# A change to a kernel

A Trainium2 kernel in raw Bass. Each change is traced through the code before it is run; then its result is given, and at the end why.

## The inputs

From the reference program:

~~~python
kernel_name = 'mk_xattn_ffn_d1_seqx_r2_444e0b'
~~~

The reference program's inputs, by name, type and shape:

~~~text
x: float32 [4, 2048, 512]
ctx_512: float32 [4, 77, 256]
L0_xattn_Wq: float32 [512, 512]
L0_xattn_bq: float32 [512]
L0_xattn_Wk: float32 [256, 512]
L0_xattn_bk: float32 [512]
L0_xattn_Wv: float32 [256, 512]
L0_xattn_bv: float32 [512]
L0_xattn_Wo: float32 [512, 512]
L0_xattn_bo: float32 [512]
L0_ffn_gate_w: float32 [8, 512]
L0_ffn_expert_w: float32 [8, 512, 512]
~~~

## The kernel

This version passes the check below. Parts that the changes do not touch are left out, as marked.

~~~python
import math
from contextlib import ExitStack
import concourse.bass as bass
from concourse import mybir
F32, F32R, F16, BF16, I32 = (mybir.dt.float32, mybir.dt.float32r, mybir.dt.float16,
                             mybir.dt.bfloat16, mybir.dt.int32)
ALU = mybir.AluOpType
ACT = mybir.ActivationFunctionType
X = mybir.AxisListType.X
P = 128
B, LQ, DM = 4, 2048, 512
LK, DC = 77, 256
H = 16
DK = DM // H
E = 8
EPS = 1e-5
KT = DM // P
CT = DC // P
HG = P // DK
TPC = 4
CH = TPC * P
NCHUNK = B * LQ // CH
CPB = NCHUNK // B
P_DVE = 2
KR = 3 * DK + 1
VR = 96
VC = DK + 1
NTOK = B * LQ
REGION = NTOK + P
ROW = DM + 3
C_RSTD, C_NMR, C_ID = DM, DM + 1, DM + 2
NTILE = NTOK // P + E
UNROLL = 8
SCALE = 1.0 / float(DK) ** 0.5
TOP = 16384.0
def order(text):
    names = [(w.rstrip("0123456789"), w) for w in text.split()]
    return [(kind, *(int(d) for d in w[len(kind):])) for kind, w in names]
STEPS = order("""
    T0 T1 NM C0 T2 C1 T3 O0 C2 S00 S01 Q0 S02 S03 O1 S10 M00 C3 S11 M01 Q1 S12 PV0 S13 M02 GC M03 M10 S20 S21 M11 M12
    O2 M13 S22 S23 Q2 R S30 S31 PV1 M20 Q3 S32 M21 S33 M22 PV2 M23 O3 M30 GX PV3 M31 M32 M33
""")
VECTOR = order("""
    T0 T1 NM C0 T2 C1 K T3 O0 B0 P00 P01 C2 Q0 O1 M00 B1 L0 C3 M01 L1 P10 P11 L2 Q1 M02 GC M03 L3 M10 M11 H P20 LE P21
    M12 V0 O2 M13 B2 Q2 R V1 M20 SL P30 Q3 M21 M22 M23 V2 P31 O3 M30 B3 GX VE M31 M32 M33 V3
""")
SCALAR = order("""
    T0 T1 C0 T2 C1 T3 S00 S01 C2 Q0 S02 S03 C3 S10 S11 Q1 S12 S13 S20 S21 S22 S23 Q2 X0 S30 S31 Q3 S32 X1 X2 S33 X3
""")
GPSIMD = order("""
    A0 A1 A2 P02 P03 A3 P12 P13 F P22 P23 P32 P33 G D
""")
STEPS_LAST = order("""
    NM C0 C1 C2 C3 O0 S00 S01 O1 S02 S03 O2 S10 S11 GC O3 S12 S13 E00 E01 S20 S21 R PV0 E02 E03 S22 S23 E10 E11
    PV1 S30 S31 E12 E13 S32 S33 E20 E21 PV2 E22 E23 PV3
""")
VECTOR_LAST = order("""
    NM C0 C1 C2 C3 O0 B0 P00 P01 O1 B1 O2 B2 P10 GC H O3 B3 VE P11 E00 E01 P20 R SL V0 E02 E03 P21 E10 E11 V1 P30 E12
    E13 P31 E20 E21 V2 E22 E23 V3
""")
SCALAR_LAST = order("""
    C0 C1 C2 C3 S00 S01 S02 S03 S10 S11 S12 S13 E00 E01 S20 S21 E02 E03 S22 S23 E10 E11 S30 S31 E12 E13 S32 S33
    E20 E21 E22 E23
""")
STEPS_END = order("""
    C0 C1 C2 C3 E30 O0 E31 GC E32 O1 R E33 O2 E40 E41 O3 E42 E43 E50 E51 E52 E53 E60 E61 E62 E63 E70 E71 E72 E73
""")
VECTOR_END = order("""
    C0 C1 C2 C3 E30 O0 B0 E31 GC H E32 O1 B1 R PD SL E33 TA O2 B2 E40 E41 O3 B3 VE TB E42 E43 E50 E51 E52 E53
    E60 E61 E62 E63 E70 E71 E72 E73
""")
SCALAR_END = order("""
    C0 C1 C2 C3 E30 E31 E32 E33 E40 E41 E42 E43 E50 E51 E52 E53 E60 E61 E62 E63 E70 E71 E72 E73
""")
FRONT, CORE, TAIL = {"T", "Q", "M", "GX"}, {"NM", "S", "PV", "P", "V", "K", "A"}, {"C", "O", "GC", "R", "B", "H", "VE", "SL", "G", "D"}
NEXT = {"X", "L", "LE", "F"}
BANKED = {"T", "C", "NM", "Q", "M", "O", "GX", "GC", "R", "E"}
SPLIT = {"T", "C", "Q", "E"}
WB, SB = 4, 2
def steps_of(front, core, tail, new=False, table=STEPS):
    return [s for s in table if (s[0] in FRONT and front) or (s[0] in CORE and core) or (s[0] in TAIL and tail)
            or (s[0] in NEXT and new)]
assert VECTOR.index(("GC",)) < VECTOR.index(("GX",))
assert STEPS[-1] == ("M", KT - 1, TPC - 1)
for _pe, _dve, _act in ((STEPS, VECTOR, SCALAR), (STEPS_LAST, VECTOR_LAST, SCALAR_LAST), (STEPS_END, VECTOR_END, SCALAR_END)):
    for _kinds, _table in ((BANKED, _dve), (SPLIT, _act)):
        assert [s for s in _pe if s[0] in _kinds] == [s for s in _table if s[0] in _kinds]
ENDINGS = {id(STEPS): (STEPS_LAST, STEPS_END), id(VECTOR): (VECTOR_LAST, VECTOR_END),
           id(SCALAR): (SCALAR_LAST, SCALAR_END)}
class Chunk:
    def __init__(self, b, c):
        self.b, self.c = b, c
    def plus(self, k):
        return Chunk(self.b, self.c + k)
    @property
    def static(self):
        return isinstance(self.b, int)
    @property
    def n(self):
        return self.b * CPB + self.c
    @property
    def slot(self):
        return self.c % CPB
    @property
    def batch(self):
        return self.b + self.c // CPB
    def is_(self, k):
        return self.static and self.n == k
    def steps(self, table=STEPS):
        i = self.n if self.static else 1
        if i >= NCHUNK - 1 and id(table) in ENDINGS:
            return ENDINGS[id(table)][i - NCHUNK + 1]
        return steps_of(i < NCHUNK - 1, 0 <= i < NCHUNK, i >= 1, i < NCHUNK - 2, table)
    def number(self, what, kinds):
# ... lines 115 to 117 left out
        k = own.index(what)
        if self.is_(-1):
            return k
        if self.is_(0):
            return first + k
        if self.is_(NCHUNK):
            before = len([s for s in STEPS_LAST if s[0] in kinds])
            return first + second + full * (NCHUNK - 2) + before + k
        return (self.n - 1) * full + (first + second + k)
def build(nc, x, ctx, Wq, bq, Wk, bk, Wv, bv, Wo, bo, gate_w, expert_w, out):
    es = ExitStack()
    sems = {}
    def sb(name, shape, dt=F32, stack=es):
        return stack.enter_context(nc.sbuf_tensor(name, shape, dt))
    def sem(name):
        if name not in sems:
            sems[name] = es.enter_context(nc.semaphore(name))
        return sems[name]
    def wait_alone(eng, name, value):
        eng.wait_ge(sem(name), value)
        eng.sem_inc(sem("waited_alone"))
    def steps(eng, name):
        n = [0]
        def do(ins):
            n[0] += 1
            ins.then_inc(sem(name), 1)
            eng.wait_ge(sem(name), n[0])
        return do
    rows = nc.dram_tensor("rows_by_expert", [E * REGION + 2 * P, ROW], F32)
    rows = rows.ap()
    k_st = nc.dram_tensor("key_stacks", [3 * DK, H, B + 1, LK], F32).ap()
# ... lines 149 to 153 left out
    S_WQ, S_WO, S_G, S_V, S_WG, S_E = range(6)
# ... lines 155 to 163 left out
    slot = sb("slot", [P, 2, TPC], I32)
    attention = ExitStack()
    def sa(name, shape, dt=F32):
        return sb(name, shape, dt, attention)
# ... lines 168 to 177 left out
    bo_rep = sa("bo_rep", [P, DM])
# ... lines 179 to 203 left out
    SLOT = 2 * KT * DM * 2
    def at(name, shape, dt, where, more=0):
        return nc.alloc_sbuf_tensor_at(name, shape, dt, offset=low + place[where] + more)
    def slot_at(name, shape, dt, k, more=0):
        return at(name, shape, dt, "experts", k * SLOT + more)
    xt = [slot_at(f"xt_{c}", [P, TPC, DM], F32, k) for c, k in ((0, 1), (1, 2), (2, 0))]
# ... lines 210 to 217 left out
    def row_factors(m, pool, do):
        par = m.slot % 2
        wait_alone(pool, "ln2_stats", m.n + 1)
        do(nc.gpsimd.tensor_tensor(pay[:, par, :, C_RSTD], ve2[:], pows[:, 0, :], ALU.pow))
        do(nc.gpsimd.tensor_tensor(mv2[:, :, 1], mv2[:, :, 0], pay[:, par, :, C_RSTD], ALU.mult))
        nc.gpsimd.tensor_scalar(pay[:, par, :, C_NMR], mv2[:, :, 1], -1.0, None, ALU.mult)\
            .then_inc(sem("pay_stats"), 1)
    def scatter(m, pool):
        par = m.slot % 2
        wait_alone(pool, "slot_ready", m.n + 1)
        wait_alone(pool, "pay_stats", m.n + 2)
        for t in range(TPC):
            nc.gpsimd.indirect_dma_start(
                out=rows, out_offset=bass.IndirectOffsetOnAxis(ap=slot[:, par, t:t + 1], axis=0),
                in_=pay[:, par, t, :], in_offset=None).then_inc(sem(f"scattered{par}"), 16)
    def load_keys(sp, b):
        sp.dma_start(k_next[0:3 * DK, :, :].bitcast(F32), k_st[:, :, bass.ds(b, 1), :].rearrange("p h a s -> p h (a s)"))\
            .then_inc(sem("keys_in"), 16)
    def build_k(b):
        nc.vector.wait_ge(sem("keys_in"), 16 * (b + 1))
        for j in range(HG):
            src = k_next[0:DK, j:H:HG, :].bitcast(F32)
            ins = nc.vector.tensor_copy(k_cur[j * DK:(j + 1) * DK, :, j * LK:(j + 1) * LK], src)
        ins.then_inc(sem("k_built"), 1)
    def stack_k(tt, b):
        wait_alone(tt, "k_built", b + 1)
        tt.tensor_copy(k_now[0:3 * DK, :, :], k_next[0:3 * DK, :, :].bitcast(F32)).then_inc(sem("stack_built"), 1)
    def copy_v(b):
        for dst, src in zip(v_now, v_all):
            ins = nc.vector.tensor_copy(dst[:], src[:, bass.ds(b, 1), :, :].rearrange("p a h k -> p (a h) k"))
        ins.then_inc(sem("v_built"), 1)
    with ExitStack() as st:
        def sp_(name, shape, dt=F32):
            return sb(name, shape, dt, st)
# ... lines 252 to 257 left out
        BQ, BK, BO, BV = range(4)
# ... lines 259 to 269 left out
        M_CX, M_WV = 6, 7
        onesf = sp_("onesf", [P, P])
        NB = 8
        bank = [st.enter_context(nc.psum_tensor(f"prep{i}", [P, 512], F32)) for i in range(NB)]
# ... lines 274 to 280 left out
        def ready(eng, *u):
            if u in by_dve:
                eng.wait_ge(sem("prep_dve"), by_dve.index(u) + 1)
            else:
                eng.wait_ge(sem("prep_act"), by_act.index(u) + 1)
        @blk.sync
        def _(sp):
            def load(dst, src, name):
                sp.dma_start(dst, src).then_inc(sem(name), 16)
            def by_feature(v):
                return v.rearrange("(t p) -> p t", p=P)
# ... lines 292 to 329 left out
            def reduce_max():
                c0, c1 = reductions.pop(0)
                pool.wait_ge(sem("mx_in"), 3 - len(reductions))
                nc.gpsimd.partition_all_reduce(mx[:, c0:c1], mx[:, c0:c1], P, bass.bass_isa.ReduceOp.max)\
                    .then_inc(sem("mx_out"), 1)
# ... lines 335 to 361 left out
            def sum_of(dst, pairs):
                for n, (a, b_) in enumerate(pairs):
                    ins = nc.tensor.matmul(dst, a, b_, start=n == 0, stop=n == len(pairs) - 1)
                return ins
# ... lines 366 to 415 left out
        def _(act):
# ... lines 417 to 419 left out
            def scaled(dst, src, col):
                act.wait_ge(sem(f"scale{col}"), 1)
                return nc.scalar.activation(dst, src, ACT.Identity, scale=scl[:, col:col + 1])
            def filled(*u):
                act.wait_ge(sem("prep_filled"), uses.index(u) + 1)
                return bank[uses.index(u) % NB]
# ... lines 426 to 459 left out
            for t in range(TPC):
                nc.scalar.activation(xn[:, t, :], xt[0][:, t, :], ACT.Identity, scale=rstd[:, t:t + 1],
                                     bias=nmr[:, t:t + 1]).then_inc(sem("xn_ready"), 1)
        @blk.vector
        def _(dve):
            do = steps(dve, "dve_prep")
            XY = mybir.AxisListType.XY
            def scales(c):
                col = slice(c, c + 1)
                do(nc.vector.tensor_scalar(mx[:, col], mx[:, col], 1e-25, None, ALU.max))
                do(nc.vector.tensor_scalar(inv[:, col].bitcast(I32), mx[:, col].bitcast(I32), 0x7F800000, None,
                                           ALU.bitwise_and))
                do(nc.vector.tensor_scalar(inv[:, col], inv[:, col], 1.0 / TOP, None, ALU.mult))
                do(nc.vector.reciprocal(scl[:, col], inv[:, col]))
                dve.sem_inc(sem(f"scale{c}"))
            def bound(c, a, b, terms):
                do(nc.vector.tensor_tensor(mx[:, c:c + 1], mx[:, a:a + 1], mx[:, b:b + 1], ALU.mult))
                do(nc.vector.tensor_scalar(mx[:, c:c + 1], mx[:, c:c + 1], float(terms), None, ALU.mult))
            def absmax(col, src, rows=P):
                return nc.vector.tensor_reduce(mx[0:rows, col:col + 1], src, XY, ALU.max,
                                               apply_absolute_value=True)
            def lo(dst, src, scale, hi):
                return nc.vector.scalar_tensor_tensor(out=dst, in0=src, scalar=scale, in1=hi, op0=ALU.mult,
                                                      op1=ALU.subtract)
# ... lines 484 to 491 left out
            def after_cx():
                dve.wait_ge(sem("ld_cx"), 16)
                absmax(M_CX, cx[:], LK)
                dve.wait_ge(sem("ld_wv"), 16)
                absmax(M_WV, craw["v"][:]).then_inc(sem("mx_in"), 1)
            def before_k():
                absmax(S_G, gT[:])
            def before_v():
                dve.wait_ge(sem("mx_out"), 1)
                bound(S_V, M_CX, M_WV, DC)
                scales(S_V)
                dve.wait_ge(sem("ld_wo"), 16)
                absmax(S_WO, wraw["o"][:]).then_inc(sem("mx_in"), 1)
            def wq_max():
                dve.wait_ge(sem("ld_wq"), 16)
                absmax(S_WQ, wraw["q"][:]).then_inc(sem("mx_in"), 1)
                dve.wait_ge(sem("mx_out"), 2)
                scales(S_WO)
                scales(S_G)
                bound(S_WG, S_WO, S_G, DM)
                scales(S_WG)
                dve.wait_ge(sem("mx_out"), 3)
                scales(S_WQ)
            def wo_lo():
                dve.wait_ge(sem("wo_hi"), 1)
                lo(wo[1][:], wraw["o"][:], scl[:, S_WO:S_WO + 1], wo[0][:])
            def wq_lo():
                dve.wait_ge(sem("wq_hi"), 1)
                lo(wq[1][:], wraw["q"][:], scl[:, S_WQ:S_WQ + 1], wq[0][:])
            def gate_split():
                do(nc.vector.tensor_scalar(gt[:, :, 0, :], gT[:], scl[:, S_G:S_G + 1], None, ALU.mult))
                lo(gt[:, :, 1, :], gT[:], scl[:, S_G:S_G + 1], gt[:, :, 0, :])
                nc.vector.tensor_scalar(bq_s[:], bvec[:, BQ, :], scl[:, S_WQ:S_WQ + 1], None, ALU.mult)
                nc.vector.tensor_scalar(exp_scale[:], inv[:, S_WQ:S_WQ + 1], SCALE, None, ALU.mult)
                nc.vector.tensor_tensor(inv_y[:], inv[:, S_WO:S_WO + 1], inv[:, S_V:S_V + 1], ALU.mult)
                nc.vector.tensor_tensor(inv_gc[:], inv[:, S_WG:S_WG + 1], inv[:, S_V:S_V + 1], ALU.mult)
            def chunk_0():
                dve.wait_ge(sem("x_in0"), 16)
                for t in range(TPC):
                    last = nc.vector.bn_stats(bst[:, t, :], xt[0][:, t, :])
                do(last)
                for t in range(TPC):
                    last = nc.vector.bn_aggr(mv[:, t, :], bst[:, t, :])
                do(last)
                nc.vector.tensor_scalar(ve[:], mv[:, :, 1], EPS, None, ALU.add).then_inc(sem("ln_stats"), 1)
            jobs = {("cx", 0): after_cx, ("g",): before_k, ("k", KT - 1): before_v, vs[0]: wq_max, vs[1]: gate_split,
                    ("wgT",): chunk_0, ("bo",): wo_lo, vs[3]: wq_lo}
# ... lines 539 to 580 left out
    def load_rows(sp, t, u):
        first = sp.value_load(tab[0:1, 0, bass.ds(t, 1)], min_val=0, max_val=E * REGION)
        sp.dma_start(row[:, u, :], rows[bass.ds(first, P), :]).then_inc(sem(f"row_in{u}"), 16)
    with ExitStack() as st:
# ... lines 585 to 591 left out
        def late(name, shape, dt=F32):
            size = 4 * math.prod(shape[1:])
            used_up[0] += -(-size // 32) * 32
            assert used_up[0] <= 16384 - 576
            return at(name, shape, dt, "q_st", used_up[0] - -(-size // 32) * 32)
# ... lines 597 to 605 left out
        which = late("which", [P, NTILE])
# ... lines 607 to 610 left out
        sbank = [st.enter_context(nc.psum_tensor(f"scoresT{c}", [P, 512], F32)) for c in range(SB)]
        obank = st.enter_context(nc.psum_tensor("pv", [P, TPC, 256], F32))
        wbank = [st.enter_context(nc.psum_tensor(f"work{c}", [P, 512], F32)) for c in range(WB)]
# ... lines 614 to 616 left out
        def use(i, *what):
            return i.number(what, BANKED)
        def bank_of(i, *what):
            j = i if i.static else Chunk(0, 1)
            return wbank[j.number(what, BANKED) % WB]
        def iterations(eng, iteration):
            iteration(Chunk(0, -1))
            iteration(Chunk(0, 0))
            with eng.Fori(0, B - 1) as b:
                for c in range(CPB):
                    iteration(Chunk(b, c + 1))
            for c in range(CPB):
                iteration(Chunk(B - 1, c + 1))
        def has_ln(i):
            return not i.static or i.n + 2 < NCHUNK
        class OwnCount:
            def __init__(self, per):
                self.per, self.before, self.done = per, 0, 0
            def begin(self, i):
                if not i.static:
                    if i.c == 1:
                        self.before += self.done
                    else:
                        assert self.done == self.per, self.done
                    self.base = (i.n - 1) * self.per + self.before
                else:
                    self.before += self.done + (self.per * (CPB * (B - 1) - 1) if i.n == NCHUNK - 3 else 0)
                    self.base = self.before
                self.done = 0
            def value(self):
                return self.base + self.done
        def p_lo(tt, eng, i, g, j):
            wait_alone(eng, "exp_done", H * i.n + g * HG + j + 1 + SB)
            return tt.tensor_tensor(pp[1][0:LK, g % 2, j, :], pf[:, j, :], pp[0][0:LK, g % 2, j, :], ALU.subtract)
        @blk.sync
        def _(sp):
            def pass_expert(e):
                sp.wait_ge(sem("e_summed"), e - 1)
                sp.dma_start(pay[:, e % 2, :, 0:DM], expert_w[e].rearrange("(t p) h -> p t h", p=P))\
                    .then_inc(sem(f"e_pre{e % 2}"), 16)
            def iteration(i):
                if not i.is_(-1) and not i.is_(NCHUNK):
                    sp.wait_ge(sem("work_used"), use(i, "NM") + 1)
                    sp.dma_start(q_st[3 * DK:KR, :, :].bitcast(F32), nmT[:].bitcast(F32))\
                        .then_inc(sem("max_stacked"), 16)
                if i.is_(0):
                    pass_expert(KT)
                    pass_expert(KT + 1)
                if not i.static or 1 <= i.n <= NCHUNK - 3:
                    n = i.plus(2)
                    wait_alone(sp, "work_used", use(i.plus(-1), "O", TPC - 1) + 1)
                    sp.dma_start(xt[n.slot][:],
                                 xv[bass.ds(n.n, 1), :, :, :].rearrange("a p t d -> p (a t) d"))\
                        .then_inc(sem(f"x_in{n.slot}"), 16)
                if i.slot == 0 and 0 <= (i.n if i.static else 1) < NCHUNK:
                    wait_alone(sp, "stack_built", i.batch + 1)
                    load_keys(sp, i.batch + 1)
                for kind, *at in i.steps():
                    if kind == "Q":
                        g, = at
                        if g % 2 and not i.is_(-1):
                            wait_alone(sp, "scores_ready", H * i.n + (g + 1) * HG)
                        if g % 2 or i.static:
                            sp.wait_ge(sem("work_used"), use(i, "Q", g) + 1)
                        for part, half in ((0, 0), (1, 1), (2, 0)) if g % 2 else ():
                            for j in range(HG):
                                sp.dma_start(
                                    q_st[part * DK:(part + 1) * DK, (g - 1) * HG + j:(g + 1) * HG:HG, :].bitcast(F32),
                                    q[half][j * DK:(j + 1) * DK, g - 1:g + 1, :].bitcast(F32))\
                                    .then_inc(sem(f"q_stacked{g // 2}"), 16)
                        if g < 2 and (i.is_(-1) or i.is_(0)):
                            pass_expert((i.n + 1) * KT + g + 2)
                if i.is_(NCHUNK - 1):
                    sp.wait_ge(sem("work_used"), use(i.plus(-1), "M", KT - 1, TPC - 1) + 1)
                    sp.wait_ge(sem("max_stacked"), 16 * NCHUNK)
                    for half in range(2):
                        sp.wait_ge(sem(f"q_stacked{half}"), 16 * 3 * HG * NCHUNK)
                    for e in range(E - 1):
                        sp.dma_start(er[e][:], expert_w[e].rearrange("(t p) h -> p t h", p=P))\
                            .then_inc(sem(f"e_in{e}"), 16)
            iterations(sp, iteration)
            sp.wait_ge(sem("keys_in"), 16 * (B + 1))
            sp.wait_ge(sem("table_ready"), 1)
            sp.wait_ge(sem("padded"), 16 * (E + 1))
            for par in range(2):
                sp.wait_ge(sem(f"scattered{par}"), 16 * TPC * (NCHUNK // 2) + 16)
            for u in range(UNROLL):
                load_rows(sp, u, u)
        @blk.gpsimd
        def _(pool):
            own = OwnCount(4)
            def do(ins):
                own.done += 1
                ins.then_inc(sem("pool_step"), 1)
                wait_alone(pool, "pool_step", own.value())
            def ln(n):
                wait_alone(pool, "ln_stats", n.n + 1)
                if not n.is_(0):
                    wait_alone(pool, "xn_ready", TPC * n.n)
                nc.gpsimd.tensor_tensor(std[:, n.slot % 2, :], ve[:], pows[:, 1, :], ALU.pow)
                do(nc.gpsimd.tensor_tensor(rstd[:], ve[:], pows[:, 0, :], ALU.pow))
                do(nc.gpsimd.tensor_tensor(nmr[:], mv[:, :, 0], rstd[:], ALU.mult))
                nc.gpsimd.tensor_scalar(nmr[:], nmr[:], -1.0, None, ALU.mult).then_inc(sem("factors_ready"), 1)
            def x_plus_bo(i, t):
                if t == 0 and not i.is_(0):
                    wait_alone(pool, "xn_ready", TPC * (i.n + 1))
                nc.gpsimd.tensor_tensor(xt[i.slot][:, t, :], xt[i.slot][:, t, :], bo_rep[:], ALU.add)\
                    .then_inc(sem("x_plus_bo"), 1)
            def iteration(i):
                own.begin(i)
                for kind, *at in i.steps(GPSIMD):
                    if kind == "F":
                        ln(i.plus(2))
                    elif kind == "A":
                        x_plus_bo(i, *at)
                    elif kind == "P":
                        p_lo(nc.gpsimd, pool, i, *at).then_inc(sem("p_lo_pool"), 1)
                        if at == [KT - 1, HG - 1] and i.slot == CPB - 1 and not i.is_(NCHUNK - 1):
                            stack_k(nc.gpsimd, i.plus(1).batch)
                    elif i.is_(NCHUNK):
                        pass
                    elif kind == "G":
                        row_factors(i.plus(-1), pool, do)
                    else:
                        scatter(i.plus(-1), pool)
            spare = rows[E * REGION + P:E * REGION + 2 * P, :]
            for par in range(2):
                nc.gpsimd.dma_start(spare[:, par * 2 * TPC:(par + 1) * 2 * TPC], pows[:].rearrange("p a t -> p (a t)"))\
                    .then_inc(sem(f"scattered{par}"), 16)
            for p_ in pp:
                nc.gpsimd.memset(p_[:], 0.0).then_inc(sem("p_clear"), 1)
            iterations(pool, iteration)
            wait_alone(pool, "scores_ready", H * NCHUNK)
            do = steps(pool, "pool_experts")
            do(nc.gpsimd.iota(region[:], pattern=[[REGION, E]], base=0, channel_multiplier=0,
                              allow_small_or_imprecise_dtypes=True))
            do(nc.gpsimd.iota(row_p[:], pattern=[[0, 1]], base=0, channel_multiplier=1,
                              allow_small_or_imprecise_dtypes=True))
            do(nc.gpsimd.iota(tile[:], pattern=[[1, NTILE]], base=0, channel_multiplier=0,
                              allow_small_or_imprecise_dtypes=True))
            do(nc.gpsimd.memset(zrow[:], 0.0))
            do(nc.gpsimd.memset(zrow[:, C_ID:C_ID + 1].bitcast(I32), 1 << 20))
            pool.nop().then_inc(sem("e_consts"), 1)
            nc.gpsimd.dma_start(rows[E * REGION:E * REGION + P, :], zrow[:]).then_inc(sem("padded"), 16)
            pool.wait_ge(sem("pads_ready"), 1)
            for e in range(E):
                nc.gpsimd.indirect_dma_start(
                    out=rows, out_offset=bass.IndirectOffsetOnAxis(ap=pads[:, e:e + 1], axis=0),
                    in_=zrow[:], in_offset=None).then_inc(sem("padded"), 16)
            last = Chunk(B - 1, CPB - 1)
            row_factors(last, pool, do)
            scatter(last, pool)
            pool.wait_ge(sem("padded"), 16 * (E + 1))
            for par in range(2):
                pool.wait_ge(sem(f"scattered{par}"), 16 * TPC * (NCHUNK // 2) + 16)
        @blk.tensor
        def _(pe):
            HL = ((0, 0), (1, 0), (0, 1))
            def product(dst, a, bm, first=True, final=True):
                for n, (ia, ib) in enumerate(HL):
                    ins = nc.tensor.matmul(dst, a[ia], bm[ib], start=first and n == 0, stop=final and n == 2)
                return ins
            def used(i, *what):
                pe.wait_ge(sem("work_used"), use(i, *what) + 1)
            def transposed(ps, src):
                for k in range(KT):
                    ins = nc.tensor.transpose(ps[:, k * P:(k + 1) * P], src[:, k * P:(k + 1) * P], ident[:])
                return ins
            def scores(i, g, j):
                n = g * HG + j
                if n == 0:
                    pe.wait_ge(sem("max_stacked"), 16 * (i.n + 1))
                if j == 0 and g % 2 == 0:
                    pe.wait_ge(sem(f"q_stacked{g // 2}"), 16 * 3 * HG * (i.n + 1))
                pe.wait_ge(sem("exp_done"), H * i.n + n + 1)
                if n == 0:
                    pe.wait_ge(sem("stack_built"), i.batch + 1)
                nc.tensor.matmul(sbank[n % SB][0:LK, :], k_now[0:KR, n, :], q_st[0:KR, n, :], start=True, stop=True)\
                    .then_inc(sem("scores_ready"), 1)
            def values(i, g):
                G = KT * i.n + g
                if g == 0:
                    pe.wait_ge(sem("v_built"), i.batch + 1)
                pe.wait_ge(sem("p_lo_ready"), P_DVE * (G + 1) + HG)
                pe.wait_ge(sem("p_lo_pool"), (HG - P_DVE) * (G + 1) + HG)
                pe.wait_ge(sem("normalised"), G + 1)
                for t in range(TPC):
# ... lines 804 to 809 left out
            def banked(i, kind, *at):
                k = use(i, kind, *at)
                if not (i.is_(-1) and k < WB):
                    pe.wait_ge(sem("work_used"), k - WB + 1)
                ps = bank_of(i, kind, *at)
                if kind == "T":
                    pe.wait_ge(sem("xn_ready"), i.plus(1).n * TPC + at[0] + 1)
                    return transposed(ps, xn[:, at[0], :])
                if kind == "C":
# ... lines 819 to 884 left out
            def iteration(i):
                for kind, *at in i.steps():
                    if kind == "S":
                        scores(i, *at)
                    elif kind == "PV":
                        values(i, *at)
                    else:
                        banked(i, kind, *at).then_inc(sem("work_filled"), 1)
            iterations(pe, iteration)
        @blk.scalar
        def _(act):
            act.nop().then_inc(sem("exp_done"), SB)
            def normalised_x(n, t):
                if t == 0:
                    act.wait_ge(sem("factors_ready"), n.n + 1)
                nc.scalar.activation(xn[:, t, :], xt[n.slot][:, t, :], ACT.Identity, scale=rstd[:, t:t + 1],
                                     bias=nmr[:, t:t + 1]).then_inc(sem("xn_ready"), 1)
            def sum_expert(n):
                act.wait_ge(sem(f"e_pre{n % 2}"), 16 * (n // 2 + 1))
                w = pay[:, n % 2, :, 0:DM]
                nc.scalar.activation(w, w, ACT.Abs, accum_out=e_sum[:, n:n + 1]).then_inc(sem("e_summed"), 1)
            def iteration(i):
                for kind, *at in i.steps(SCALAR):
                    if kind == "X":
                        act.wait_ge(sem("work_filled"), use(i, "T", *at) + 1)
                        normalised_x(i.plus(2), *at)
                    elif kind in SPLIT:
                        act.wait_ge(sem("work_filled"), use(i, kind, *at) + 1)
                        ps = bank_of(i, kind, *at)
                        if kind == "E":
                            e, k = at
                            if (e, k) == (0, 0):
                                act.wait_ge(sem("e_scale"), 1)
                                act.wait_ge(sem("work_used"), use(i, "O", TPC - 1) + 1)
                            ins = nc.scalar.activation(e_w[:, e, 0, k, :], ps[:, :], ACT.Identity,
                                                       scale=scl[:, S_E:S_E + 1])
                        elif kind == "Q":
                            ins = nc.scalar.activation(q[0][:, at[0], :], ps[:, :], ACT.Identity,
                                                       bias=bq_s[:, at[0]:at[0] + 1])
                        else:
                            dst = (xnT if kind == "T" else cT)[0][:, :, at[0] * P:(at[0] + 1) * P]
                            ins = nc.scalar.activation(dst, ps[:, :].rearrange("p (k n) -> p k n", k=KT), ACT.Copy)
                        ins.then_inc(sem("hi_ready"), 1)
                        if kind == "Q" and (i.is_(-1) or i.is_(0)):
                            sum_expert((i.n + 1) * KT + at[0])
                    elif kind == "S":
                        g, j = at
                        G = KT * i.n + g
                        if j == 0:
                            act.wait_ge(sem("values_ready"), G + 1)
                        if j < P_DVE:
                            act.wait_ge(sem("p_lo_ready"), P_DVE * (G - 1) + j + 1 + HG)
                        else:
                            act.wait_ge(sem("p_lo_pool"), (HG - P_DVE) * (G - 1) + j - P_DVE + 1 + HG)
                        n = g * HG + j
                        if i.is_(0) and n == 0:
                            act.wait_ge(sem("p_clear"), 2)
                        act.wait_ge(sem("scores_ready"), H * i.n + n + 1)
                        nc.scalar.activation(pf[:, j, :], sbank[n % SB][0:LK, :], ACT.Exp, scale=exp_scale[0:LK, :])
                        nc.scalar.activation(pp[0][0:LK, g % 2, j, :], sbank[n % SB][0:LK, :], ACT.Exp,
                                             scale=exp_scale[0:LK, :]).then_inc(sem("exp_done"), 1)
            iterations(act, iteration)
        @blk.vector
        def _(dve):
            own = OwnCount(19)
            def mark(ins):
                own.done += 1
                ins.then_inc(sem("dve_step"), 1)
            def do(ins):
                mark(ins)
                dve.wait_ge(sem("dve_step"), own.value())
# ... lines 956 to 960 left out
            def ln_stats(n, t):
                if t == 0:
                    dve.wait_ge(sem(f"x_in{n.slot}"), 16 * (n.batch + 1))
                ins = nc.vector.bn_stats(bst[:, t, :], xt[n.slot][:, t, :])
                if t == TPC - 1:
                    mark(ins)
            def ln_end(n):
                wait_alone(dve, "dve_step", own.value())
                if not n.is_(0):
                    wait_alone(dve, "factors_ready", n.n)
                for t in range(TPC):
                    ins = nc.vector.bn_aggr(mv[:, t, :], bst[:, t, :])
                do(ins)
                nc.vector.tensor_scalar(ve[:], mv[:, :, 1], EPS, None, ALU.add).then_inc(sem("ln_stats"), 1)
            def ln(n):
                for t in range(TPC):
                    ln_stats(n, t)
                ln_end(n)
            def lo(i, kind, at, *more):
# ... lines 980 to 987 left out
                if kind == "Q":
                    ins = nc.vector.scalar_tensor_tensor(out=q[1][:, at, :], in0=ps[:, :], scalar=bq_s[:, at:at + 1],
                                                         in1=q[0][:, at, :].bitcast(F32), op0=ALU.add,
                                                         op1=ALU.subtract)
                else:
# ... lines 993 to 995 left out
                ins.then_inc(sem("work_used"), 1)
            def normalise(i, g):
                dve.wait_ge(sem("values_ready"), KT * i.n + g + 1 + 2)
                o = obank[:, :, 0:HG * VC].rearrange("p t (j k) -> p t j k", j=HG)
                do(nc.vector.reciprocal(den[:], o[:, :, :, DK]))
                nc.vector.tensor_tensor(cc[:, :, g * P:(g + 1) * P].rearrange("p t (j k) -> p t j k", j=HG),
                                        o[:, :, :, 0:DK], den[:].unsqueeze(3).to_broadcast([P, TPC, HG, DK]), ALU.mult)\
                    .then_inc(sem("normalised"), 1)
            def halves(ps):
                return ps[:, 0:TPC * 2 * E].rearrange("p (t s e) -> p t e s", t=TPC, s=2)
            def by_tile(ps):
                return ps[:, 0:TPC * E].rearrange("p (t e) -> p t e", t=TPC)
            def banked(i, kind, *at):
                dve.wait_ge(sem("work_filled"), use(i, kind, *at) + 1)
                ps = bank_of(i, kind, *at)
                if kind == "M":
                    g, t = at
                    return nc.vector.tensor_reduce(negmax[:, t, g * HG:(g + 1) * HG],
                                                   ps[:, 0:HG * LK].rearrange("p (j s) -> p j s", j=HG), X, ALU.max,
                                                   negate=True)
                if kind == "NM":
                    return nc.vector.tensor_copy(nmT[:], ps[0:H, :])
                if kind == "GX":
                    n = i.plus(1).slot
                    do(nc.vector.tensor_reduce(gx[:, n % 2], halves(ps), X, ALU.add))
                    do(nc.vector.tensor_tensor(gx[:, n % 2], gx[:, n % 2], std[:, n % 2, :].unsqueeze(2)
                                               .to_broadcast([P, TPC, E]), ALU.mult))
                    return nc.vector.scalar_tensor_tensor(out=gx[:, n % 2], in0=gx[:, n % 2], scalar=inv[:, S_G:S_G + 1],
                                                          in1=gate_c[:].unsqueeze(1).to_broadcast([P, TPC, E]),
                                                          op0=ALU.mult, op1=ALU.add)
                m = i.plus(-1)
                par = m.slot % 2
                if kind == "O":
                    t, = at
                    if t == 0:
                        dve.wait_ge(sem(f"scattered{par}"), 16 * TPC * (m.b * (CPB // 2) + m.c // 2) + 16)
                    dve.wait_ge(sem("x_plus_bo"), TPC * m.n + t + 1)
                    return nc.vector.scalar_tensor_tensor(out=pay[:, par, t, 0:DM], in0=ps[:, :], scalar=inv_y[:],
                                                          in1=xt[m.slot][:, t, :], op0=ALU.mult, op1=ALU.add)
                if kind == "GC":
                    do(nc.vector.tensor_reduce(lg[:], halves(ps), X, ALU.add))
                    return nc.vector.scalar_tensor_tensor(out=lg[:], in0=lg[:], scalar=inv_gc[:], in1=gx[:, m.slot % 2],
                                                          op0=ALU.mult, op1=ALU.add)
                do(nc.vector.tensor_tensor(lg[:], by_tile(ps), base[:].unsqueeze(1).to_broadcast([P, TPC, E]),
                                           ALU.add))
                if i.is_(NCHUNK - 3):
                    expert_max(ps)
                if i.is_(NCHUNK - 2):
                    expert_scale(ps)
                return nc.vector.tensor_tensor(base[:], ps[:, TPC * E:(TPC + 1) * E], base[:], ALU.add)
            once = steps(dve, "dve_experts")
            def expert_max(ps):
                once(nc.vector.tensor_reduce(mx_1[:], ps[0:1, P:2 * P], X, ALU.max))
                once(nc.vector.tensor_scalar(mx_1[:], mx_1[:], 1e-25, None, ALU.max))
                once(nc.vector.tensor_scalar(mx_1[:].bitcast(I32), mx_1[:].bitcast(I32), 0x7F800000, None,
                                             ALU.bitwise_and))
                nc.vector.tensor_copy(mx_2[:], mx_1[:]).then_inc(sem("e_max"), 1)
            def expert_scale(ps):
                c = slice(S_E, S_E + 1)
                once(nc.vector.tensor_scalar(inv[:, c], ps[:, P:P + 1], 1.0 / TOP, None, ALU.mult))
                nc.vector.reciprocal(scl[:, c], inv[:, c]).then_inc(sem("e_scale"), 1)
            def pad_rows(i):
                dve.wait_ge(sem("e_consts"), 1)
                dve.wait_ge(sem("work_used"), use(i, "R") + 1)
                once(nc.vector.tensor_scalar(padf[:], base[:], row_p[:], None, ALU.add))
                nc.vector.tensor_copy(pads[:], padf[:]).then_inc(sem("pads_ready"), 1)
            def tiles_of_experts(i):
                once(nc.vector.tensor_tensor(ntf[:], base[:], region[:], ALU.subtract))
                once(nc.vector.tensor_scalar(ntf[:], ntf[:], float(P - 1), None, ALU.add))
                once(nc.vector.tensor_copy(nti[:], ntf[:]))
                once(nc.vector.tensor_scalar(nti[:], nti[:], 7, None, ALU.logical_shift_right))
                once(nc.vector.tensor_copy(ntf[:], nti[:]))
                once(nc.vector.tensor_scalar(jump[:], ntf[:], -float(P), float(REGION), ALU.mult, ALU.add))
                once(nc.vector.tensor_copy(cum[:], ntf[:]))
                for e in range(1, E):
                    once(nc.vector.tensor_tensor(cum[:, e:e + 1], cum[:, e:e + 1], cum[:, e - 1:e], ALU.add))
            def table(i):
                every = [P, NTILE, E]
                once(nc.vector.tensor_tensor(ge[:], tile[:].unsqueeze(2).to_broadcast(every),
                                             cum[:].unsqueeze(1).to_broadcast(every), ALU.is_ge))
                once(nc.vector.tensor_tensor(moved[:], ge[:], jump[:].unsqueeze(1).to_broadcast(every), ALU.mult))
                once(nc.vector.tensor_reduce(which[:], ge[:], X, ALU.add))
                once(nc.vector.tensor_reduce(start[:], moved[:], X, ALU.add))
                once(nc.vector.scalar_tensor_tensor(out=start[:], in0=tile[:], scalar=float(P), in1=start[:],
                                                    op0=ALU.mult, op1=ALU.add))
                once(nc.vector.tensor_scalar(start[:], start[:], float(E * REGION), None, ALU.min))
                once(nc.vector.tensor_scalar(which[:], which[:], float(E - 1), None, ALU.min))
                nc.vector.tensor_copy(tab[:, 0, :], start[:])
                nc.vector.tensor_copy(tab[:, 1, :], which[:]).then_inc(sem("table_ready"), 1)
            def one_hot(i):
                dve.wait_ge(sem("work_used"), use(i, "GC") + 1)
                do(nc.vector.tensor_reduce(lmax[:], lg[:], X, ALU.max))
                do(nc.vector.tensor_tensor(lg[:], lg[:], lmax[:].unsqueeze(2).to_broadcast([P, TPC, E]), ALU.is_ge))
                do(nc.vector.tensor_tensor(lg[:], lg[:], weight8[:].unsqueeze(1).to_broadcast([P, TPC, E]), ALU.mult))
                do(nc.vector.tensor_reduce(lmax[:], lg[:], X, ALU.max))
                nc.vector.tensor_tensor(oh[:], lg[:], lmax[:].unsqueeze(2).to_broadcast([P, TPC, E]), ALU.is_equal)\
                    .then_inc(sem("one_hot"), 1)
            def ln2_stats(i, t):
                dve.wait_ge(sem("work_used"), use(i, "O", t) + 1)
                ins = nc.vector.bn_stats(bst2[:, t, :], pay[:, i.plus(-1).slot % 2, t, 0:DM])
                if t == TPC - 1:
                    mark(ins)
            def ln2_end(i):
                wait_alone(dve, "dve_step", own.value())
                wait_alone(dve, "pay_stats", i.n)
                for t in range(TPC):
                    ins = nc.vector.bn_aggr(mv2[:, t, :], bst2[:, t, :])
                do(ins)
                nc.vector.tensor_scalar(ve2[:], mv2[:, :, 1], EPS, None, ALU.add).then_inc(sem("ln2_stats"), 1)
            def slots(i):
                par = i.plus(-1).slot % 2
                dve.wait_ge(sem("work_used"), use(i, "R") + 1)
                do(nc.vector.tensor_tensor(lg[:], lg[:], oh[:], ALU.mult))
                do(nc.vector.tensor_reduce(slotf[:], lg[:], X, ALU.add))
                nc.vector.tensor_copy(slot[:, par, :], slotf[:])
                do(nc.vector.tensor_copy(pay[:, par, :, C_ID].bitcast(I32), token[:]))
                nc.vector.tensor_scalar(token[:], token[:], float(CH), None, ALU.add).then_inc(sem("slot_ready"), 1)
            own_parts = {
                "P": lambda i, g, j: p_lo(nc.vector, dve, i, g, j).then_inc(sem("p_lo_ready"), 1), "V": normalise, "B": ln2_stats, "VE": ln2_end, "H": one_hot, "SL": slots,
                "PD": pad_rows, "TA": tiles_of_experts, "TB": table,
                "L": lambda i, t: ln_stats(i.plus(2), t), "LE": lambda i: ln_end(i.plus(2)),
            }
            def iteration(i):
                own.begin(i)
                if i.is_(-1):
                    ln(Chunk(0, 1))
                if i.is_(NCHUNK - 3):
                    dve.wait_ge(sem("e_summed"), E)
                    nc.vector.tensor_reduce(mx_e[:], e_sum[:], X, ALU.max).then_inc(sem("e_max"), 1)
                for kind, *at in i.steps(VECTOR):
                    if kind in SPLIT:
                        lo(i, kind, *at)
                    elif kind in BANKED:
                        banked(i, kind, *at).then_inc(sem("work_used"), 1)
                    elif kind == "K":
                        if i.slot == CPB - 1 and not i.is_(NCHUNK - 1):
                            dve.wait_ge(sem("work_used"), use(i.plus(-1), "M", KT - 1, TPC - 1) + 1)
                            build_k(i.plus(1).batch)
                    elif kind in NEXT and i.is_(-1):
                        pass
                    else:
                        own_parts[kind](i, *at)
                        if (kind, *at) == ("V", KT - 1) and i.slot == CPB - 1 and not i.is_(NCHUNK - 1):
                            copy_v(i.plus(1).batch)
            iterations(dve, iteration)
    U = UNROLL
    with ExitStack() as st:
# ... lines 1143 to 1145 left out
        tbank = [st.enter_context(nc.psum_tensor(f"mt{i}", [P, 512], F32)) for i in range(2)]
        obank2 = [st.enter_context(nc.psum_tensor(f"mo{i}", [P, 512], F32)) for i in range(2)]
        blk = st.enter_context(nc.Block())
        assert NTILE % U == 0
        def tiles(eng, body):
            with eng.Fori(0, NTILE // U - 1) as k:
                for u in range(U):
                    body(k * U + u, k, u)
            for u in range(U):
                body(NTILE - U + u, NTILE // U - 1, u)
        def has(t):
            return not isinstance(t, int) or t < NTILE
        @blk.sync
        def _(sp):
            with sp.Fori(1, NTILE // U) as k:
                for u in range(U):
                    sp.wait_ge(sem(f"out{u}"), 16 * k)
                    load_rows(sp, k * U + u, u)
        @blk.gpsimd
        def _(pool):
            def add(t, u):
                wait_alone(pool, "xn2_ready", t + 1)
                nc.gpsimd.tensor_tensor(row[:, u, 0:DM], row[:, u, 0:DM], xn2[:, u, :], ALU.add)\
                    .then_inc(sem("sum_ready"), 1)
            def body(t, k, u):
                if has(t + 1):
                    add(t + 1, (u + 1) % U)
                wait_alone(pool, "res_ready", t + 1 + 2)
                nc.gpsimd.indirect_dma_start(
                    out=out_rows, out_offset=bass.IndirectOffsetOnAxis(ap=row[:, u, C_ID:C_ID + 1].bitcast(I32), axis=0),
                    in_=res[:, u, :], in_offset=None, bounds_check=NTOK - 1, oob_is_err=False)\
                    .then_inc(sem(f"out{u}"), 16)
# ... lines 1178 to 1182 left out
        def _(pe):
            HL = ((0, 0), (1, 0), (0, 1))
            def tr(t, u):
                pe.wait_ge(sem("xn2_ready"), t + 1)
                pe.wait_ge(sem("t_used"), t + 1)
                for k in range(KT):
                    ins = nc.tensor.transpose(tbank[u % 2][:, k * P:(k + 1) * P], xn2[:, u, k * P:(k + 1) * P],
                                              ident[:])
                ins.then_inc(sem("t_filled"), 1)
            def mm(t, u):
                e = pe.value_load(tab[0:1, 1, bass.ds(t, 1)], min_val=0, max_val=E - 1)
                pe.wait_ge(sem("t_used"), t + 1 + 2)
                pe.wait_ge(sem("res_ready"), t + 1)
                for k in range(KT):
                    for n, (ia, ib) in enumerate(HL):
                        w = e_w[:, bass.ds(e, 1), ib, k, :].rearrange("p a n -> p (a n)")
                        ins = nc.tensor.matmul(obank2[u % 2][:, :], x2T[ia][:, u % 2, k, :], w,
                                               start=k == 0 and n == 0, stop=k == KT - 1 and n == 2)
                ins.then_inc(sem("o_filled"), 1)
            def body(t, k, u):
                if has(t + 1):
                    tr(t + 1, (u + 1) % U)
                mm(t, u)
# ... lines 1206 to 1208 left out
        def _(act):
            act.nop().then_inc(sem("o_filled"), 2)
            def body(t, k, u):
                act.wait_ge(sem("t_filled"), t + 1)
                act.wait_ge(sem("o_filled"), t + 1)
                nc.scalar.activation(x2T[0][:, u % 2, :, :], tbank[u % 2][:, :].rearrange("p (k n) -> p k n", k=KT),
                                     ACT.Copy).then_inc(sem("t_hi"), 1)
            tiles(act, body)
        @blk.vector
        def _(dve):
            dve.nop().then_inc(sem("t_used"), 2)
            dve.nop().then_inc(sem("res_ready"), 2)
            def norm(t, loads, u):
                dve.wait_ge(sem(f"row_in{u}"), 16 * loads)
                nc.vector.tensor_scalar(xn2[:, u, :], row[:, u, 0:DM], row[:, u, C_RSTD:C_RSTD + 1],
                                        row[:, u, C_NMR:C_NMR + 1], ALU.mult, ALU.add).then_inc(sem("xn2_ready"), 1)
            def lo(t, u):
                dve.wait_ge(sem("t_hi"), t + 1)
                nc.vector.tensor_tensor(x2T[1][:, u % 2, :, :], tbank[u % 2][:, :].rearrange("p (k n) -> p k n", k=KT),
                                        x2T[0][:, u % 2, :, :], ALU.subtract).then_inc(sem("t_used"), 1)
            def body(t, k, u):
                if has(t + 2):
                    norm(t + 2, k + (u + 2) // U + 1, (u + 2) % U)
                if has(t + 1):
                    lo(t + 1, (u + 1) % U)
                dve.wait_ge(sem("o_filled"), t + 1 + 2)
                dve.wait_ge(sem("sum_ready"), t + 1)
                nc.vector.scalar_tensor_tensor(out=res[:, u, :], in0=obank2[u % 2][:, :], scalar=inv[:, S_E:S_E + 1],
                                               in1=row[:, u, 0:DM], op0=ALU.mult, op1=ALU.add)\
                    .then_inc(sem("res_ready"), 1)
# ... lines 1239 to 1244 left out
_INS = ['x', 'ctx_512', 'L0_xattn_Wq', 'L0_xattn_bq', 'L0_xattn_Wk', 'L0_xattn_bk', 'L0_xattn_Wv', 'L0_xattn_bv',
        'L0_xattn_Wo', 'L0_xattn_bo', 'L0_ffn_gate_w', 'L0_ffn_expert_w']
def kernel(**inputs):
# ... lines 1248 to 1252 left out
    for name in _INS:
        a = _np.ascontiguousarray(inputs[name])
        arrays[f"in_{name}"] = a
        args.append(nc.dram_tensor(f"in_{name}", a.shape, mybir.dt.from_np(a.dtype), kind="ExternalInput").ap())
    args.append(nc.dram_tensor("out_0", (B, LQ, DM), F32, kind="ExternalOutput").ap())
# ... lines 1258 to 1261 left out
~~~

## The check

Each version is built for the chip and then run in the instruction-level simulator with its race detector on. The run must end, and the outputs must be finite and agree with the reference within bounds. A version can fail by a data race, a semaphore race, a deadlock, NaN or inf, wrong values, a read of memory that it has not written, or a refusal by the build. The simulator fills memory that was never written with NaN and refuses most reads of bytes that still belong to an earlier tile.

## Change 1, to the kernel above

~~~diff
--- before.py
+++ after.py
@@ -21,7 +21,7 @@
 CH = TPC * P
 NCHUNK = B * LQ // CH
 CPB = NCHUNK // B
-P_DVE = 2
+P_DVE = 0
 KR = 3 * DK + 1
 VR = 96
 VC = DK + 1
@@ -41,22 +41,21 @@
     O2 M13 S22 S23 Q2 R S30 S31 PV1 M20 Q3 S32 M21 S33 M22 PV2 M23 O3 M30 GX PV3 M31 M32 M33
 """)
 VECTOR = order("""
-    T0 T1 NM C0 T2 C1 K T3 O0 B0 P00 P01 C2 Q0 O1 M00 B1 L0 C3 M01 L1 P10 P11 L2 Q1 M02 GC M03 L3 M10 M11 H P20 LE P21
-    M12 V0 O2 M13 B2 Q2 R V1 M20 SL P30 Q3 M21 M22 M23 V2 P31 O3 M30 B3 GX VE M31 M32 M33 V3
+    T0 T1 NM C0 T2 C1 K T3 O0 B0 C2 Q0 O1 M00 B1 L0 C3 M01 L1 L2 Q1 M02 GC M03 L3 M10 M11 H LE M12 V0 O2 M13 B2 Q2 R
+    V1 M20 SL Q3 M21 M22 M23 V2 O3 M30 B3 GX VE M31 M32 M33 V3
 """)
 SCALAR = order("""
     T0 T1 C0 T2 C1 T3 S00 S01 C2 Q0 S02 S03 C3 S10 S11 Q1 S12 S13 S20 S21 S22 S23 Q2 X0 S30 S31 Q3 S32 X1 X2 S33 X3
 """)
 GPSIMD = order("""
-    A0 A1 A2 P02 P03 A3 P12 P13 F P22 P23 P32 P33 G D
+    A P00 P01 P02 P03 P10 P11 P12 P13 F P20 P21 P22 P23 P30 P31 P32 P33 G D
 """)
 STEPS_LAST = order("""
     NM C0 C1 C2 C3 O0 S00 S01 O1 S02 S03 O2 S10 S11 GC O3 S12 S13 E00 E01 S20 S21 R PV0 E02 E03 S22 S23 E10 E11
     PV1 S30 S31 E12 E13 S32 S33 E20 E21 PV2 E22 E23 PV3
 """)
 VECTOR_LAST = order("""
-    NM C0 C1 C2 C3 O0 B0 P00 P01 O1 B1 O2 B2 P10 GC H O3 B3 VE P11 E00 E01 P20 R SL V0 E02 E03 P21 E10 E11 V1 P30 E12
-    E13 P31 E20 E21 V2 E22 E23 V3
+    NM C0 C1 C2 C3 O0 B0 O1 B1 O2 B2 GC H O3 B3 VE E00 E01 R SL V0 E02 E03 E10 E11 V1 E12 E13 E20 E21 V2 E22 E23 V3
 """)
 SCALAR_LAST = order("""
     C0 C1 C2 C3 S00 S01 S02 S03 S10 S11 S12 S13 E00 E01 S20 S21 E02 E03 S22 S23 E10 E11 S30 S31 E12 E13 S32 S33
@@ -717,11 +716,10 @@
                 do(nc.gpsimd.tensor_tensor(rstd[:], ve[:], pows[:, 0, :], ALU.pow))
                 do(nc.gpsimd.tensor_tensor(nmr[:], mv[:, :, 0], rstd[:], ALU.mult))
                 nc.gpsimd.tensor_scalar(nmr[:], nmr[:], -1.0, None, ALU.mult).then_inc(sem("factors_ready"), 1)
-            def x_plus_bo(i, t):
-                if t == 0 and not i.is_(0):
-                    wait_alone(pool, "xn_ready", TPC * (i.n + 1))
-                nc.gpsimd.tensor_tensor(xt[i.slot][:, t, :], xt[i.slot][:, t, :], bo_rep[:], ALU.add)\
-                    .then_inc(sem("x_plus_bo"), 1)
+            def x_plus_bo(i):
+                wait_alone(pool, "xn_ready", TPC * (i.n + 1))
+                nc.gpsimd.dma_start(xt[i.slot][:], bo_rep[:].unsqueeze(1).to_broadcast([P, TPC, DM]), accum_op=ALU.add)\
+                    .then_inc(sem(f"x_plus_bo{i.slot % 2}"), 16)
             def iteration(i):
                 own.begin(i)
                 for kind, *at in i.steps(GPSIMD):
@@ -1029,7 +1027,7 @@
                     t, = at
                     if t == 0:
                         dve.wait_ge(sem(f"scattered{par}"), 16 * TPC * (m.b * (CPB // 2) + m.c // 2) + 16)
-                    dve.wait_ge(sem("x_plus_bo"), TPC * m.n + t + 1)
+                    dve.wait_ge(sem(f"x_plus_bo{par}"), 16 * (m.b * (CPB // 2) + m.c // 2 + 1))
                     return nc.vector.scalar_tensor_tensor(out=pay[:, par, t, 0:DM], in0=ps[:, :], scalar=inv_y[:],
                                                           in1=xt[m.slot][:, t, :], op0=ALU.mult, op1=ALU.add)
                 if kind == "GC":
~~~

### Trace

1. The diff, in order:
 - `P_DVE` 2 to 0: alters the counts on `p_lo_ready` and `p_lo_pool`.
 - `VECTOR`, `VECTOR_LAST`: all `P` steps dropped (with their `exp_done` waits).
 - `GPSIMD`: `A0..A3` become one `A`; all sixteen `Pgj` listed.
 - `x_plus_bo`: four adds become one accumulating DMA of `bo_rep` into `xt[i.slot]`, semaphores `x_plus_bo0/1`, +16; the chunk 0 exemption is gone.
 - `O` evacuation: waits on `x_plus_bo{par}`.

2. Credits. HG = 128/32 = 4. `values` waits `p_lo_ready >= P_DVE * (G + 1) + HG`, now 4 for every G. The initial increments are in unprinted lines. The old scalar waits need 4 at G=0, j=1 before any `p_lo` can run, so a credit of at least 4 exists on `p_lo_ready`, and likewise on `p_lo_pool` (old j=3: -2+1+1+4 = 4). New pool wait in `S`: 4(G-1)+j+1+4. At G=0 this is 1,2,3,4: met by credit. At G=1, j=0 it is 5: `P00` finished. At the last G=63, j=3 it is 256 = 4 + 252, which is G=62, j=3. `values` asks 4(G+1)+4: at G=63, 260 = 4 + 64*4. The counts close.

3. Buffers of P. Can `pf[:, j]` or `pp` be overwritten too early? Act rewrites `pf[:, j]` only after the pool subtraction of G-1, j. `pp[1][..., g % 2, j]` is written after `exp_done` of the same (g, j), and that exp sat behind `values_ready >= G + 1`, so the PE read of G-2 is over. `p_clear >= 2` orders the memsets before the first exp. Operands are SBUF only; the Trainium skill's rule that GpSimd cannot touch PSUM is respected, since `p_lo` reads `pf` and `pp`.

4. Waits lost on the Vector queue. What leaned on its `exp_done` waits?
 - `lo` for `Q` writes `q[1]`: its `work_filled` or `hi_ready` order is partly unprinted, but PE `Q0` sits after `S00`, which waits `q_stacked0`; `Q2` sits after `S20`, which waits `q_stacked1`. PE order carries it.
 - `NM` writes `nmT`: PE fills `NM` after the previous iteration's scores waited `max_stacked`.
 - `copy_v` follows `V3`, which waits `values_ready` for the last group.
 - `PD`, `TA`, `TB` write over `q_st`; `V3` of chunk 15 waits for PV3, after every score in PE order.
 - `O0` in iteration 1 writes `pay` after the scalar sums: Vector first takes `T0` behind Act's hi copy of the same iteration, after the sums in Act's order.
None needs the removed waits.

5. Same-engine neighbours in the new lists. `H LE`: `ln_end` waits `dve_step` for `L3`. `B3 VE` and `R SL` have own waits. `L1 L2` write different columns of `bst`. `GC H` waits `work_used`. No adjacent read-after-write without a wait appears.

6. Assertions. The banked order of new `VECTOR` is T0 T1 NM C0 T2 C1 T3 O0 C2 Q0 O1 M00 C3 M01 Q1 M02 GC M03 M10 M11 M12 O2 M13 Q2 R M20 Q3 M21 M22 M23 O3 M30 GX M31 M32 M33, equal to `STEPS`. `VECTOR_LAST`: NM C0-C3 O0 O1 O2 GC O3 E00 E01 R E02 E03 E10..E23, equal. `OwnCount(19)` counts `mark`, which `P` never used; `OwnCount(4)` is F's 2 plus G's 2. `A` parses to `("A",)`, so `x_plus_bo(i)` gets one argument.

7. Does the pool queue now close a cycle? Pool order is A, P0x, P1x, F, P2x, P3x, G, D. F waits for `LE` on Vector, which needs PE through M11. PE before M11 needs scores to S21, hence exps up to S13, which need only P03, and PV0, which needs P00 to P03. All precede F. After F, Act's S30 waits P20, whose exp S20 needs values_ready for PV0, already reachable. X0 needs F's factors, also free by then. G waits `VE`, before M31 in Vector; VE needs O3 and PE up to O3, so P0x to P2x suffice (PE passes PV2 first). P33 before G needs S33, whose PE work precedes without G. `P00` of the next iteration is behind G and D, which ask nothing of that iteration. No cycle.

8. Accumulating DMA, legality. SWDGE from GpSimd, SBUF to SBUF, F32 both sides, source `[P, TPC, DM]` with a zero step. The Trainium skill allows accumulation on the GpSimd queue only and lets a source repeat; the destination names each element once.

9. Who touches `xt` beside it? The skill warns that an accumulate races any unordered access of its bytes.
 - Before: Act's normalisation is awaited by `xn_ready >= TPC * (i.n + 1)`. Chunk 0: 4, supplied by the prep block. Chunk 15: 64. The `bn_stats` reads precede `ln_stats`, then the factors, then Act. The load of x precedes those.
 - After: `O` of the same chunk waits the full 16. The reload into the same slot is issued after `work_used` of `O3` for that chunk (iteration i reloads slot of chunk i-2). Act's writes to `e_w` at (0,0) also follow O3 of chunk 14.

10. Counts on `x_plus_bo{par}`. m=(0,0): 16*1 on 0. m=(0,1): 16 on 1. m=(0,2): 32. m=(1,0): 16*(2+0+1) = 48, third even chunk is 4: DMAs 0,2,4 give 48. m=(3,3): 16*(6+1+1) = 128, eight odd DMAs. On the issuing side c=4 in the loop has slot 0, parity 0, agreeing.

11. Can two DMAs be in flight on one of them? `xn_ready` for chunk i+2 is met already at the end of iteration i, so that wait alone does not separate A(i) and A(i+2). The pool queue, however, passes G of iteration i+1 first: `row_factors` waits `ln2_stats >= m.n + 1` for m = i, raised by `VE` after O3 of chunk i, whose Vector wait took the full 16. So A(i+2) is issued after every wait for A(i) has passed. Two semaphores by parity are enough for A(i) and A(i+1). `bo_rep` is only read.

12. Weighing. Counts, slot reuse, list assertions and queue order all close. The riskiest new access is the DMA's read-modify-write of `xt`, closed by `wait_alone(pool, "xn_ready", TPC * (i.n + 1))` ahead and `dve.wait_ge(sem(f"x_plus_bo{par}"), ...)` behind, with `ln2_stats` separating successive uses of one semaphore. What remains open is only unprinted credits and builder behaviour. The forecast is a pass.

Verdict before the run: it passes the check (chance of passing: 85 in 100).

### Result

The version passed the check. It also gave the right result on a Trainium2 chip.

## Why change 1 passed

A near version failed with a semaphore race:

~~~text
SemaphoreRace: DVE (I-8599) waits for semaphore $172 x_plus_bo >= 16, which can be met by Pool (I-1073) (incremented it to 16) and also by Pool (I-1147) (incremented it to 32): on hardware the wait may pass after either.
~~~

From that version to this one:

~~~diff
--- before.py
+++ after.py
@@ -720,5 +720,5 @@
                 wait_alone(pool, "xn_ready", TPC * (i.n + 1))
                 nc.gpsimd.dma_start(xt[i.slot][:], bo_rep[:].unsqueeze(1).to_broadcast([P, TPC, DM]), accum_op=ALU.add)\
-                    .then_inc(sem("x_plus_bo"), 16)
+                    .then_inc(sem(f"x_plus_bo{i.slot % 2}"), 16)
             def iteration(i):
                 own.begin(i)
@@ -1028,5 +1028,5 @@
                     if t == 0:
                         dve.wait_ge(sem(f"scattered{par}"), 16 * TPC * (m.b * (CPB // 2) + m.c // 2) + 16)
-                    dve.wait_ge(sem("x_plus_bo"), 16 * (m.n + 1))
+                    dve.wait_ge(sem(f"x_plus_bo{par}"), 16 * (m.b * (CPB // 2) + m.c // 2 + 1))
                     return nc.vector.scalar_tensor_tensor(out=pay[:, par, t, 0:DM], in0=ps[:, :], scalar=inv_y[:],
                                                           in1=xt[m.slot][:, t, :], op0=ALU.mult, op1=ALU.add)
~~~

The riskiest point is the semaphore of the new accumulating DMA. `A` of chunk 1 is issued at the head of iteration 1, gated only by `xn_ready`. The `O` evacuation of chunk 0 runs in that same iteration, and `F` and `G`, the first pool steps of that iteration that wait on Vector, come after `A`. So the DMAs of chunks 0 and 1 can both be in flight.

On one semaphore that is ambiguous. The near version's message says so: the wait for `x_plus_bo >= 16` could be met by the Pool increment to 16 or by the one to 32. The Trainium skill's DMA page gives the chip's reason: engines finish independently, so two DMAs sharing a semaphore can fill each other's count.

Here `.then_inc(sem(f"x_plus_bo{i.slot % 2}"), 16)` and the matching wait with `par` separate neighbouring chunks. Chunks 0 and 2 share a semaphore, but between them the pool passes `G` of iteration 1. `row_factors` there waits `ln2_stats` at 1, raised by `VE` after the last `O` step of chunk 0, whose wait for 16 had passed. The counts agree: (0,0) 16, (0,2) 32, (1,0) 48, (3,3) 128.

The read-modify-write of `xt` stands after `xn_ready` at `TPC * (i.n + 1)` and before `O`. The reload follows the last `O` step of the slot's old chunk.

The trace in hindsight. Step 11 decided it, with the counts of step 10: parity separates neighbours, and `ln2_stats` separates chunks two apart.

Step 2 is false in "before any `p_lo` can run". Old `P00` needed `exp_done` at 3, which the first `S00` exp supplies on top of the credit of 2, so it could run before the j=1 wait for 4. That wait alone does not prove a credit of 4; the old j=0 wait proves 3.

Step 7 is false in "VE needs O3 and PE up to O3". Vector takes `M30` and `GX` before `VE`, so PE must reach `GX`; that still precedes `PV3`, and the conclusion stands.

Step 2's credit, and step 4's orders for `q[1]` and `pay`, leaned on left-out lines. The pass settles the credit: nothing printed raises `p_lo_ready` now, yet `values` waits for 4. The chip run gave the right result.

To carry over. When per-tile engine adds become one DMA per chunk, check whether the next chunk's DMA can be issued before the wait on this one has passed and before this one has completed; if so, give them separate semaphores and find the wait that separates two DMAs on the same one.
